# A change to a kernel

A Trainium2 kernel in Tile for eight cores. Each change is traced through the code before it is run; then its result is given, and at the end why.

## The inputs

From the reference program:

~~~python
kernel_name = 'mk_adaln_d1_jaxref_r4_ee8f5a'
_drawn_inputs = setup_float32
def setup_float32(seed: int=0):
    np.random.seed(seed)
    _w = jnp.asarray
    def _L0_attn_setup():
        import jax, jax.numpy as jnp
        import numpy as np
        DIM = 256
        HEADS = 16
        HEAD_DIM = DIM // HEADS
        SCALE = float(HEAD_DIM ** (-0.25))
        ROPE_BASE = 10000.0
        def apply_rope(x):
            B, N, H, D = x.shape
            half = D // 2
            inv_freq = 1.0 / ROPE_BASE ** (jnp.arange(half, dtype=jnp.float32) / half)
            freqs = jnp.arange(N, dtype=jnp.float32)[:, None] * inv_freq[None, :]
            cos = jnp.cos(freqs)[None, :, None, :].astype(x.dtype)
            sin = jnp.sin(freqs)[None, :, None, :].astype(x.dtype)
            x1, x2 = (x[..., :half], x[..., half:])
            return jnp.concatenate([x1 * cos - x2 * sin, x1 * sin + x2 * cos], axis=-1)
        key = jax.random.key(0)
        k1, k2, k3 = jax.random.split(key, 3)
        x = jax.random.normal(k1, (4, 1024, DIM), dtype=jnp.float32)
        w_qkv = jax.random.normal(k2, (DIM, 3 * DIM), dtype=jnp.float32) * 0.02
        w_out = jax.random.normal(k3, (DIM, DIM), dtype=jnp.float32) * 0.02
        return {'x': x, 'w_qkv': w_qkv, 'w_out': w_out}
    _L0_attn_in = _L0_attn_setup()
    def _L0_ffn_setup():
        import jax, jax.numpy as jnp
        import numpy as np
        B, S, D, H, E = (2, 512, 256, 1024, 8)
        key = jax.random.key(0)
        k0, k1, k2, k3 = jax.random.split(key, 4)
        x = jax.random.normal(k0, (B, S, D), dtype=jnp.float32)
        router_w = jax.random.normal(k1, (E, D), dtype=jnp.float32) * 0.02
        w1 = jax.random.normal(k2, (E, D, H), dtype=jnp.float32) * 0.02
        w2 = jax.random.normal(k3, (E, H, D), dtype=jnp.float32) * 0.02
        return {'x': x, 'router_w': router_w, 'w1': w1, 'w2': w2}
    _L0_ffn_in = _L0_ffn_setup()
    _L0_c = _w((lambda *s: np.random.randn(*s).astype(np.float32) * 0.05)(8, 256))
    _L0_wmod = _w((lambda *s: np.random.randn(*s).astype(np.float32) * 0.05)(256, 6 * 256) * 256 ** (-0.5))
    _d = {'L0_attn_x': _L0_attn_in['x'], 'L0_attn_w_qkv': _L0_attn_in['w_qkv'], 'L0_attn_w_out': _L0_attn_in['w_out'], 'L0_ffn_router_w': _L0_ffn_in['router_w'], 'L0_ffn_w1': _L0_ffn_in['w1'], 'L0_ffn_w2': _L0_ffn_in['w2'], 'L0_c': _L0_c, 'L0_wmod': _L0_wmod}
    _x0 = _d['L0_attn_x']
    _d['L0_attn_x'] = jax.random.normal(jax.random.fold_in(jax.random.key(0), 1), (8, 512, 256), dtype=_x0.dtype)
    del _x0
    return _d
def setup_float32(seed=0):
    import zlib
    import numpy as np
    out = dict(_drawn_inputs(seed))
    spreads = {}
    factors = {'L0_attn_w_qkv': 8.0,
     'L0_attn_w_out': 8.0,
     'L0_ffn_router_w': 3.299,
     'L0_ffn_w1': 2.946,
     'L0_ffn_w2': 2.867,
     'L0_c': 2.839,
     'L0_wmod': 2.832}
    for name, (base, spread) in spreads.items():
        noise = np.random.default_rng([zlib.crc32(name.encode()), seed]).standard_normal(out[name].shape)
        drawn = base * np.exp(spread * noise) if base else spread * noise
        out[name] = jnp.asarray(drawn.astype(out[name].dtype))
    for name, factor in factors.items():
        out[name] = (out[name] * factor).astype(out[name].dtype)
    return out
def setup_inputs():
    return {k: jnp.asarray(v).astype(jnp.bfloat16) for k, v in setup_float32(0).items()}
~~~

## The kernel

This version passes the check below. Parts that the changes do not touch are left out, as marked.

~~~python
import contextlib
import numpy as np
import concourse.bass as bass
import concourse.tile as tile
from concourse import mybir
from concourse.kernels.custom_comms.operand import get_peer_info
from concourse.libnrt import PhysicalAddress, logical_to_physical_core_id
F32 = mybir.dt.float32
I32 = mybir.dt.int32
U32 = mybir.dt.uint32
BF16 = mybir.dt.bfloat16
ALU = mybir.AluOpType
ACT = mybir.ActivationFunctionType
AX = mybir.AxisListType
P = 128
NT = 4
H = 16
E = 8
# ... lines 19 to 39 stand in the diff
def _consts():
    import ml_dtypes
    p = np.arange(P)
    cols = {}
    cols["ident"] = np.eye(P)
    cols["tri"] = (p[:, None] <= p[None, :]).astype(np.float32)
    cols["tris"] = (p[:, None] < p[None, :]).astype(np.float32)
    cols["ones"] = np.ones((P, P))
    cols["kident"] = -1000 * np.eye(P)
    cols["iota"] = np.broadcast_to(np.arange(CAP)[None, :], (P, CAP))
    bd = np.zeros((P, 8, 17))
    for h in range(8):
        bd[16 * h : 16 * h + 16, h, :] = 1
    cols["bd"] = bd.reshape(P, 136)
    inv = 1.0 / 10000.0 ** (np.arange(8, dtype=np.float32) / 8)
    fr = np.arange(512, dtype=np.float32)[:, None] * inv[None, :].astype(np.float32)
    co, si = 0.5 * np.cos(fr), 0.5 * np.sin(fr)
# ... lines 57 to 59 left out
    cols = {k: cols[k] for k in ("ident", "ones", "cos", "sin", "bd", "tri", "tris", "kident", "iota")}
# ... lines 61 to 79 left out
    return cb, off, cf, foff
def kernel(tc, ins, outs):
    nc = tc.nc
    x_d = ins["L0_attn_x"][0]
    c_d = ins["L0_c"]
    out_d = outs[0]
    cb_np, off, cf_np, foff = _consts()
    cb_d = nc.inline_tensor(cb_np, name="kconst_b")
# ... lines 88 to 94 stand in the diff
        xv = x_d.rearrange("(i p) d -> p i d", p=P)
        nc.sync.dma_start(out=xb[:, 0:2], in_=xv[:, 0:2])
        ccol = wp.tile([P, 2], BF16, name="ccol")
        nc.scalar.dma_start(out=ccol[:], in_=c_d[0, :].rearrange("(k p) -> p k", p=P))
        cb = wp.tile([P, cb_np.shape[1]], BF16, name="cb")
        nc.gpsimd.dma_start(out=cb[:, 0:256], in_=cb_d[:, 0:256])
        nc.sync.dma_start(out=xb[:, 2:4], in_=xv[:, 2:4])
        wm = fr.tile([P, 2, 1536], BF16, name="wm")
        wmv = ins["L0_wmod"].rearrange("(k p) n -> p k n", p=P)
        nc.sync.dma_start(out=wm[:, :, 0:512], in_=wmv[:, :, 0:512])
        wqkv = fr.tile([P, 2, 768], BF16, name="wqkv")
# ... lines 106 to 109 left out
        cf = wp.tile([P, cf_np.shape[1]], F32, name="cf")
        nc.gpsimd.dma_start(out=cf[:], in_=cf_d[:, :])
        nc.sync.dma_start(out=wm[:, :, 512:1536], in_=wmv[:, :, 512:1536])
        wo = fr.tile([P, 2, 256], BF16, name="wo")
        nc.sync.dma_start(out=wo[:], in_=ins["L0_attn_w_out"].rearrange("(k p) n -> p k n", p=P))
        rw = wp.tile([E, 256], BF16, name="rw")
        nc.sync.dma_start(out=rw[:], in_=ins["L0_ffn_router_w"][:, :])
        w1 = wp.tile([P, E, 2, 1024], BF16, name="w1")
        w2 = wp.tile([P, E, 8, 256], BF16, name="w2")
# ... lines 119 to 126 left out
        qT = fr.tile([P, 2, 512], BF16, name="qT")
        kE = fr.tile([P, 2, 512], BF16, name="kE")
        kO = fr.tile([P, 2, 512], BF16, name="kO")
        hT = fr.tile([P, 2, 512], BF16, name="hT")
        vx = [fr.tile([P, H, 17], BF16, name=f"vx{i}") for i in range(NT)]
        for i in range(NT):
            nc.gpsimd.memset(vx[i][:, :, 16:17], 1.0)
        eps = wp.tile([P, 1], F32, name="eps")
# ... lines 135 to 141 stand in the diff
        wog = fr.tile([P, 2, 256], BF16, name="wog")
        mv1 = fr.tile([P, NT, 2], F32, name="mv1")
        mv2 = fr.tile([P, NT, 2], F32, name="mv2")
        rs1 = fr.tile([P, NT], F32, name="rs1")
        rs2 = fr.tile([P, NT], F32, name="rs2")
        lg = wp.tile([P, NT, E], F32, name="lg")
        mx = wp.tile([P, NT, 8], F32, name="mx")
        m2 = wp.tile([P, NT, 8], F32, name="m2")
        mk = wp.tile([P, NT, E], F32, name="mk")
        sel = wp.tile([P, NT, E], BF16, name="sel")
        pc = wp.tile([P, NT, 2 * E], F32, name="pc")
        pos, cw = pc[:, :, 0:E], pc[:, :, E : 2 * E]
# ... lines 154 to 160 stand in the diff
        Pm = wp.tile([P, NT, E, CAP], BF16, name="Pm")
        tt = {}
# ... lines 163 to 175 stand in the diff
                return fn
            V, A, G, M = nc.vector, nc.scalar, nc.gpsimd, nc.tensor
            sil = wp.tile([P, 2], F32, name="sil")
            silh = wp.tile([P, 2], BF16, name="silh")
            sill = wp.tile([P, 2], F32, name="sill")
            en = wp.tile([P, 2], F32, name="en")
            silR = fr.tile([P, 2, 2, P], BF16, name="silR")
            @op
            def en0():
                A.activation(out=en[:], in_=ccol[:], func=ACT.Exp, scale=-1.0)
            @op
            def si1():
                V.tensor_scalar(en[:], en[:], 1.0, None, ALU.add)
            @op
            def si2():
                V.reciprocal(en[:], en[:])
            @op
            def si3():
                V.tensor_tensor(sil[:], en[:], ccol[:], ALU.mult)
            @op
            def si4():
                V.tensor_copy(silh[:], sil[:])
            @op
            def sl():
                V.tensor_tensor(sill[:], sil[:], silh[:], ALU.subtract)
            @op
            def sr():
# ... lines 203 to 205 left out
            def mod_mm(pair):
                t = pmm.tile([P, 4], F32, name="mc_ps", tag="mm")
                tt["mc", pair] = t
                for vi in range(2):
                    v = (0, 1, 3, 4)[2 * pair + vi]
                    for dh in range(2):
                        for k in range(2):
                            M.matmul(
                                t[:, 2 * vi + dh : 2 * vi + dh + 1],
                                lhsT=wm[:, k, v * 256 + dh * P : v * 256 + dh * P + P],
# ... lines 216 to 219 left out
            def mod_out(pair):
                t = tt["mc", pair]
                V.tensor_scalar(mcol[:, 2 * pair + 1], t[:, 2:4], 1.0, None, ALU.add)
                V.tensor_copy(mcol[:, 2 * pair], t[:, 0:2])
            for pair in range(2):
                ops[f"mc{pair}"] = lambda pair=pair: mod_mm(pair)
                ops[f"mo{pair}"] = lambda pair=pair: mod_out(pair)
            gab = fr.tile([P, 256], F32, name="gab")
            gs = fr.tile([P, 256], F32, name="gs")
            gc = wp.tile([P, 256], F32, name="gc")
            gs1 = wp.tile([P, 256], F32, name="gs1")
            gab1 = wp.tile([P, 256], F32, name="gab1")
            def gate_mm(gi, pool, tag):
# ... lines 233 to 235 left out
                for hl in range(2):
                    for k in range(2):
                        M.matmul(
# ... lines 239 to 246 left out
            def gp():
                gate_mm(0, pmm, "mm")
            @op
            def ga():
                A.activation(out=gab[:], in_=tt["g", 0][:], func=ACT.Abs, scale=2.0)
            @op
            def gsg():
                V.tensor_scalar(gs[:], tt["g", 0][:], 0.0, 0.5, ALU.is_ge, ALU.subtract)
            @op
            def gb():
                V.scalar_tensor_tensor(gB[:, 0], gab[:], 0.5, gs[:], ALU.max, ALU.mult)
            @op
            def gp1():
                gate_mm(1, pS, "S")
            @op
            def gc1():
                A.copy(gc[:], tt["g", 1][:])
                A.activation(out=gab1[:], in_=tt["g", 1][:], func=ACT.Abs, scale=2.0)
            def gate1():
                V.tensor_scalar(gs1[:], gc[:], 0.0, 0.5, ALU.is_ge, ALU.subtract)
                V.scalar_tensor_tensor(gB[:, 1], gab1[:], 0.5, gs1[:], ALU.max, ALU.mult)
            for k in range(2):
                ops[f"wo{k}"] = lambda k=k: G.tensor_tensor(wog[:, k], wo[:, k], gB[:, 0], ALU.mult)
            @op
            def rt():
                t = tt["r", 0] = ptr.tile([P, 2, E], BF16, name="r_ps", tag="tr")
                for k in range(2):
                    M.transpose(t[:, k, :], rw[:, k * P : k * P + P], C("ident")[0:E, 0:E])
            @op
            def rc():
                V.tensor_copy(rwT[:], tt["r", 0][:])
            @op
            def rsc():
                for k in range(2):
                    V.tensor_scalar(rwS[:, k], rwT[:, k], mcol[:, 3, k : k + 1], None, ALU.mult)
            @op
            def rb():
                t = tt["b", 0] = ptr.tile([1, 2, E], F32, name="b_ps", tag="tr")
# ... lines 285 to 291 stand in the diff
                V.tensor_copy(brow[:], tt["b", 0][:])
            @op
            def rb2():
                t = tt["b", 1] = ptr.tile([P, 2, E], F32, name="b2_ps", tag="tr")
                M.matmul(
                    t[:].rearrange("p a b -> p (a b)"),
                    lhsT=onesf[0:1, :],
                    rhs=brow[:].rearrange("p a b -> p (a b)"),
                    start=True,
                    stop=True,
# ... lines 302 to 308 stand in the diff
            def aggr(key, mv, i):
                V.bn_aggr(mv[:, i, :], tt["st" + key, i][:])
            def rstd1(key, mv, i):
                t = T("lnv" + key, [P, 1], F32, ("lnv" + key, i))
                A.activation(out=t[:], in_=mv[:, i, 1:2], func=ACT.Ln, bias=eps[:])
            def rstd2(key, rs, i):
                A.activation(out=rs[:, i : i + 1], in_=tt["lnv" + key, i][:], func=ACT.Exp, scale=-0.5)
            def tile_ops(i):
                tsl = slice(i * P, i * P + P)
                state = {"first": True, "left": 4}
                def zs():
                    stats("1", i, xb[:, i, :])
                def zm():
                    aggr("1", mv1, i)
                def zl():
                    rstd1("1", mv1, i)
                def zr():
                    rstd2("1", rs1, i)
                def z():
                    t = T("z1", [P, 256], BF16, ("z1", i))
                    V.tensor_scalar(t[:], xb[:, i, :], mv1[:, i, 0:1], rs1[:, i : i + 1], ALU.subtract, ALU.mult)
                def tp():
                    t = tt["tp", i] = ptr.tile([P, 2, P], BF16, name="t_ps", tag="tr")
                    for k in range(2):
                        M.transpose(t[:, k, :], tt["z1", i][:, k * P : k * P + P], C("ident"))
                def ha():
                    V.tensor_scalar(
                        hT[:, 0, tsl], tt["tp", i][:, 0, :], mcol[:, 1, 0:1], mcol[:, 0, 0:1], ALU.mult, ALU.add
                    )
                def haa():
                    A.activation(
                        out=hT[:, 0, tsl],
                        in_=tt["tp", i][:, 0, :],
# ... lines 342 to 345 left out
                def hbv():
                    V.tensor_scalar(
                        hT[:, 1, tsl], tt["tp", i][:, 1, :], mcol[:, 1, 1:2], mcol[:, 0, 1:2], ALU.mult, ALU.add
                    )
                def hb():
                    A.activation(
                        out=hT[:, 1, tsl],
                        in_=tt["tp", i][:, 1, :],
# ... lines 354 to 357 left out
                def qk():
                    t = tt["qk", i] = pmm.tile([P, 512], F32, name="qk_ps", tag="mm")
                    for k in range(2):
                        M.matmul(t[:], lhsT=hT[:, k, tsl], rhs=wqkv[:, k, 0:512], start=(k == 0), stop=(k == 1))
                def qkb():
                    t = T("qkb", [P, 32, 2, 8], BF16, ("qkb", i))
                    A.copy(t[:].rearrange("p a b c -> p (a b c)"), tt["qk", i][:])
                def v():
                    t = tt["v", i] = pmm.tile([P, 256], F32, name="v_ps", tag="mm")
                    for k in range(2):
                        M.matmul(t[:], lhsT=hT[:, k, tsl], rhs=wqkv[:, k, 512:768], start=(k == 0), stop=(k == 1))
                def vc():
                    A.copy(vx[i][:, :, 0:16], tt["v", i][:].rearrange("p (h d) -> p h d", d=16))
                def vcv():
                    V.tensor_copy(vx[i][:, :, 0:16], tt["v", i][:].rearrange("p (h d) -> p h d", d=16))
                def t1(V=V):
                    cosb = C("cos")[:, i * 16 : i * 16 + 16].unsqueeze(1).broadcast_to([P, 32, 16])
                    t = T("t1", [P, 32, 16], BF16, ("t1", i))
                    V.tensor_tensor(t[:], tt["qkb", i][:].rearrange("p a b c -> p a (b c)"), cosb, ALU.mult)
                def rot(hf, eng):
                    if ("t2", i) not in tt:
                        T("t2", [P, 32, 2, 8], BF16, ("t2", i))
                    sinb = C("sin")[:, i * 16 + 8 * hf : i * 16 + 8 * hf + 8].unsqueeze(1).broadcast_to([P, 32, 8])
                    eng.tensor_tensor(tt["t2", i][:, :, hf], tt["qkb", i][:, :, 1 - hf], sinb, ALU.mult)
                def ta():
                    rot(0, G)
                def tb():
                    rot(1, G)
                def tva():
                    rot(0, V)
                def tvb():
                    rot(1, V)
                def zz(V=V):
                    a = tt["t1", i][:].rearrange("p a b -> p (a b)")
                    V.tensor_tensor(a, a, tt["t2", i][:].rearrange("p a b c -> p (a b c)"), ALU.add)
                def ex():
                    t = T("ex", [P, 512], BF16, ("ex", i))
                    A.activation(out=t[:], in_=tt["t1", i][:].rearrange("p a b -> p (a b)"), func=ACT.Exp)
                def rl():
                    a = tt["t1", i][:].rearrange("p a b -> p (a b)")
                    V.tensor_scalar(tt["t2", i][:].rearrange("p a b c -> p (a b c)"), a, 0.0, None, ALU.max)
                def rla():
                    a = tt["t1", i][:].rearrange("p a b -> p (a b)")
                    A.activation(out=tt["t2", i][:].rearrange("p a b c -> p (a b c)"), in_=a, func=ACT.Relu)
                def em():
                    V.tensor_scalar(tt["ex", i][:], tt["ex", i][:], 1.0, None, ALU.min)
                def ph(V=V):
                    e = tt["ex", i]
                    V.tensor_tensor(e[:], e[:], tt["t2", i][:].rearrange("p a b c -> p (a b c)"), ALU.add)
                def st():
                    for half in range(2):
                        M.matmul(
                            st_ps[:, half, :],
                            lhsT=tt["ex", i][:, 256 + half * P : 256 + half * P + P],
# ... lines 412 to 414 left out
                            skip_group_check=True,
                        )
                def bd():
                    t = T("bd", [P, 2, 136], BF16, ("bd", i))
                    V.tensor_tensor(t[:], st_ps[:], C("bd").unsqueeze(1).broadcast_to([P, 2, 136]), ALU.mult)
                def kt():
                    t = tt["k", i] = ptr.tile([P, 2, P], BF16, name="k_ps", tag="tr")
                    for k in range(2):
                        M.transpose(t[:, k, :], tt["ex", i][:, 256 + k * P : 256 + k * P + P], C("ident"))
                def qt():
                    t = tt["q", i] = ptr.tile([P, 2, P], BF16, name="q_ps", tag="tr")
                    for k in range(2):
                        M.transpose(t[:, k, :], tt["ex", i][:, k * P : k * P + P], C("ident"))
                def qc():
                    A.copy(qT[:, :, tsl], tt["q", i][:])
                def qcv():
                    V.tensor_copy(qT[:, :, tsl], tt["q", i][:])
                def ke():
                    V.tensor_scalar(kE[:, :, tsl], tt["k", i][:], Fc("me"), None, ALU.mult)
                def ko():
                    V.tensor_scalar(kO[:, :, tsl], tt["k", i][:], Fc("mo"), None, ALU.mult)
                def kea():
                    A.activation(out=kE[:, :, tsl], in_=tt["k", i][:], func=ACT.Copy, scale=Fc("me"))
                def koa():
                    A.activation(out=kO[:, :, tsl], in_=tt["k", i][:], func=ACT.Copy, scale=Fc("mo"))
                def S(h):
                    for j in (2 * h, 2 * h + 1):
                        tt["S", i, j] = pS.tile([P, 4, P], F32, name="S", tag="S")
                    for idx in range(4):
                        half, par = idx // 2, idx % 2
                        for j in (2 * h, 2 * h + 1):
                            M.matmul(
                                tt["S", i, j][:, idx, :],
# ... lines 448 to 452 left out
                def mv_(j):
                    sm = tt["sm", i, j] = fs.tile([P, 4, P], BF16, name="sm", bufs=10)
                    V.tensor_tensor(
                        sm[:], tt["S", i, j][:], C("tri").unsqueeze(1).broadcast_to([P, 4, P]), ALU.mult
                    )
                def ma(j):
                    sm = tt["sm", i, j] = fs.tile([P, 4, P], BF16, name="sm", bufs=10)
                    A.copy(sm[:], tt["S", i, j][:])
                def mg(j):
                    sm = tt["sm", i, j]
                    G.affine_select(
# ... lines 464 to 471 left out
                def vi():
# ... lines 473 to 475 left out
                    for half in range(2):
                        M.matmul(
                            t[:, half * 8 : half * 8 + 8, :].rearrange("p a b -> p (a b)"),
                            lhsT=qT[:, half, tsl],
                            rhs=tt["bd", i - 1][:, half, :],
                            start=(half == 0),
                            stop=False,
                            skip_group_check=True,
                        )
                    state["first"] = False
                def av(j):
                    state["left"] -= 1
                    for idx in range(4):
                        half, par = idx // 2, idx % 2
                        h = half * 8 + 2 * j + par
                        M.matmul(
# ... lines 492 to 496 left out
                            skip_group_check=True,
                        )
                        state["first"] = False
                def dn():
                    t = T("dn", [P, H], F32, ("dn", i))
                    V.tensor_scalar(t[:], tt["o", i][:, :, 16], 1e-6, None, ALU.max)
                def dr():
                    t = tt["dn", i]
                    V.reciprocal(t[:], t[:])
                def ob():
                    o = T("ob", [P, 256], BF16, ("ob", i))
                    V.tensor_tensor(
                        o[:].rearrange("p (h d) -> p h d", d=16),
                        tt["o", i][:, :, 0:16],
                        tt["dn", i][:].unsqueeze(2).broadcast_to([P, H, 16]),
                        ALU.mult,
                    )
                def ot():
                    t = tt["ot", i] = ptr.tile([P, 2, P], BF16, name="ot_ps", tag="tr")
                    for k in range(2):
                        M.transpose(t[:, k, :], tt["ob", i][:, k * P : k * P + P], C("ident"))
                def oc():
                    t = T("oT", [P, 2, P], BF16, ("oT", i))
                    A.copy(t[:], tt["ot", i][:])
                def ocv():
                    t = T("oT", [P, 2, P], BF16, ("oT", i))
                    V.tensor_copy(t[:], tt["ot", i][:])
                def a():
                    t = tt["a", i] = pmm.tile([P, 256], F32, name="a_ps", tag="mm")
                    M.matmul(t[:], lhsT=C("ident"), rhs=xb[:, i, :], start=True, stop=False)
                    for k in range(2):
                        M.matmul(t[:], lhsT=tt["oT", i][:, k, :], rhs=wog[:, k, :], start=False, stop=(k == 1))
                def xc():
                    A.copy(x1[:, i, :], tt["a", i][:])
                def xcv():
                    V.tensor_copy(x1[:, i, :], tt["a", i][:])
                def xs():
                    stats("2", i, tt["a", i][:])
                def xm():
                    aggr("2", mv2, i)
                def xl():
                    rstd1("2", mv2, i)
                def xr():
                    rstd2("2", rs2, i)
# ... lines 541 to 550 stand in the diff
                def z2a():
                    A.activation(
                        out=z2b[:, i], in_=x1[:, i], func=ACT.Identity, scale=rs2[:, i : i + 1], bias=tt["nm", i][:]
                    )
                def zt():
                    t = tt["zt", i] = ptr.tile([P, 2, P], F32, name="zt_ps", tag="tr")
                    for dh in range(2):
                        dsl = slice(dh * P, dh * P + P)
                        M.matmul(t[:, dh], lhsT=xb[:, i, dsl], rhs=C("ident"), start=True, stop=False)
                        for k in range(2):
                            M.matmul(
                                t[:, dh], lhsT=wog[:, k, dsl], rhs=tt["oT", i][:, k, :], start=False, stop=(k == 1)
                            )
                def zc():
                    t = T("zT", [P, 2, P], F32, ("zT", i))
                    A.copy(t[:], tt["zt", i][:])
                def zcv():
                    t = T("zT", [P, 2, P], F32, ("zT", i))
                    V.tensor_copy(t[:], tt["zt", i][:])
                def l():
                    t = tt["l", i] = pmm.tile([P, E], F32, name="l_ps", tag="mm")
                    for k in range(2):
# ... lines 573 to 584 stand in the diff
                    )
                def ty():
                    V.tensor_copy(m2[:, i, 0:2], mx[:, i, 0:2])
                def tm():
                    V.match_replace(mk[:, i], m2[:, i], lg[:, i], 3.0e38)
                def ts():
                    V.tensor_scalar(sel[:, i], mk[:, i], 2.9e38, None, ALU.is_ge)
                def pp():
                    t = tt["pp", i] = pmm.tile([P, E], F32, name="pos_ps", tag="mm")
                    for j in range(i + 1):
                        M.matmul(
                            t[:],
                            lhsT=C("tris") if j == i else C("ones"),
                            rhs=sel[:, j],
                            start=(j == 0),
                            stop=False,
                        )
# ... lines 602 to 615 stand in the diff
                for h in range(2):
                    ops[f"S.{i}.{h}"] = lambda h=h: S(h)
                for j in range(4):
                    for n, fn in (("mv", mv_), ("ma", ma), ("mg", mg), ("av", av)):
# ... lines 620 to 630 stand in the diff
                        mybir.EngineType.PE,
                        mybir.EngineType.DVE,
                        mybir.EngineType.Activation,
                        mybir.EngineType.Pool,
                    }
                )
            )
            for name in ORDER.split():
                ops[name]()
        es.close()
        bp = es.enter_context(tc.sbuf_pool(name="bp", bufs=1, reuse_waits="tile"))
        posB = bp.tile([P, E, 512], BF16, name="posB")
        cwB = bp.tile([P, E, 512], BF16, name="cwB")
        posB2 = bp.tile([P, 4, 512], BF16, name="posB2")
        cwB2 = bp.tile([P, 4, 512], BF16, name="cwB2")
        mine = bp.tile([P, NT, 256], BF16, name="mine")
        every = [bp.tile([P, 7, 256], BF16, name=f"every{i}") for i in range(NT)]
        ysb = bp.tile([P, 12, 256], BF16, name="ysb")
        PT = bp.tile([P, 12, 512], BF16, name="PT")
        ss = wp.tile([P, NT], F32, name="ss")
        pcr = wp.tile([2 * E, 512], BF16, name="pcr")
# ... lines 652 to 681 stand in the diff
                for dh in range(2):
                    if dh == 1 and e == 0:
                        A.activation(
                            out=xe[:, dh],
                            in_=src[dh],
                            func=ACT.Identity,
                            scale=mcol[:, 3, dh : dh + 1],
                            bias=mcol[:, 2, dh : dh + 1],
                        )
                        continue
                    V.tensor_scalar(
                        xe[:, dh], src[dh], mcol[:, 3, dh : dh + 1], mcol[:, 2, dh : dh + 1], ALU.mult, ALU.add
                    )
            def up(e):
                ht = hts[e] = sp.tile([P, 8, CAP], BF16, name="ht", bufs=4)
                for mp in range(4):
                    h_ps = ph.tile([P, 2, CAP], F32, name="h_ps", tag="h_ps")
                    for mm in range(2):
                        m = mp * 2 + mm
                        for k in range(2):
                            M.matmul(
                                h_ps[:, mm],
                                lhsT=w1[:, e, k, m * P : m * P + P],
                                rhs=xes[e][:, k],
# ... lines 706 to 709 left out
            def down(e):
                y_ps = py.tile([P, 256], F32, name="y_ps", tag="y")
                for m in range(8):
                    M.matmul(y_ps[:], lhsT=hts[e][:, m, 0:P], rhs=w2[:, e, m], start=(m == 0), stop=(m == 7))
                V.tensor_tensor(ysb[:, e], y_ps[:], gB[:, 1], ALU.mult)
            def down_pair(g):
                y2_ps = py.tile([P, 256], F32, name="y2_ps", tag="y")
                for m in range(8):
                    for hf in range(2):
                        M.matmul(
                            y2_ps[64 * hf : 64 * hf + 64, :],
                            lhsT=hts[2 * g + hf][:, m, P:CAP],
# ... lines 722 to 725 left out
                V.tensor_tensor(ysb[:, 8 + g], y2_ps[:], gB[:, 1], ALU.mult)
            def place(s, X=V):
# ... lines 728 to 730 left out
                X.tensor_tensor(PT[:, s], eq[:], cbb, ALU.mult)
            def rows():
                t = py.tile([2 * E, 512], F32, name="row_ps", tag="y")
                for i in range(NT):
                    M.transpose(t[:, i * P : i * P + P], pc[:, i], Fc("identf"))
                A.copy(pcr[:], t[:])
                nc.sync.dma_start(out=pcd[:, :], in_=pcr[:])
            def spread():
                for k, (main, pair) in enumerate(((posB, posB2), (cwB, cwB2))):
                    nc.sync.dma_start(
                        out=main[:].rearrange("p e t -> p (e t)"),
                        in_=pcd[k * E : k * E + E, :].flatten().partition_broadcast(P),
                    )
                    pv = pcd[k * E : k * E + E, :].rearrange("(g two) t -> two g t", two=2)
                    for hf in range(2):
                        G.dma_start(out=pair[64 * hf : 64 * hf + 64], in_=pv[hf].partition_broadcast(64))
            cnt = wp.tile([P, E], F32, name="cnt")
            kf = wp.tile([P, E], F32, name="kf")
# ... lines 749 to 755 stand in the diff
                V.tensor_scalar(kf[:], cnt[:], float(CAP), None, ALU.is_gt)
                V.scalar_tensor_tensor(kf[:], cnt[:], float(CAP + P), kf[:], ALU.is_gt, ALU.add)
                V.scalar_tensor_tensor(kf[:], cnt[:], float(CAP + 2 * P), kf[:], ALU.is_gt, ALU.add)
                V.tensor_reduce(ks[:], kf[:], AX.X, ALU.add)
                V.tensor_copy(ki[:], ks[:])
            def overflow():
                trips = nc.values_load(ki[0:1, 0:1], min_val=0, max_val=24)
                with tc.If(trips > 0):
                    left = ov.tile([P, E], F32, name="left")
                    V.tensor_scalar(left[:], cnt[:], float(CAP), None, ALU.subtract)
                    posx = ov.tile([P, NT, E], F32, name="posx")
                    V.tensor_scalar(posx[:], pos, float(CAP), None, ALU.subtract)
# ... lines 768 to 774 left out
                    yo = ov.tile([P, 256], BF16, name="yo")
                    with tc.For_i(0, trips):
                        V.max(top[:], left[:])
                        V.max_index(idx[:], top[:], left[:])
                        e = nc.values_load(idx[0:1, 0:1], min_val=0, max_val=E - 1)
                        one = bass.ds(e, 1)
                        for i in range(NT):
                            V.tensor_scalar(G1[:, i], C("iota")[:, 0:P], posx[:, i, one], None, ALU.is_equal)
# ... lines 783 to 789 stand in the diff
                                    t[:, dh],
                                    lhsT=z2b[:, i, dh * P : dh * P + P],
                                    rhs=G1[:, i],
                                    start=(i == 0),
                                    stop=(i == NT - 1),
                                )
                        for dh in range(2):
                            V.tensor_scalar(
# ... lines 798 to 804 stand in the diff
                                    M.matmul(
                                        t[:, mm],
                                        lhsT=w1[:, one, k, m * P : m * P + P].rearrange("p a b -> p (a b)"),
                                        rhs=xo[:, k],
                                        start=(k == 0),
# ... lines 810 to 816 stand in the diff
                                lhsT=ho[:, m],
                                rhs=w2[:, one, m].rearrange("p a b -> p (a b)"),
                                start=(m == 0),
# ... lines 820 to 831 stand in the diff
                                    lhsT=GT[:, (2 * h + i) * P : (2 * h + i + 1) * P],
                                    rhs=yo[:],
                                    start=True,
                                    stop=True,
                                )
                            V.tensor_tensor(x1[:, 2 * h : 2 * h + 2], x1[:, 2 * h : 2 * h + 2], t[:], ALU.add)
# ... lines 838 to 844 stand in the diff
            up(0)
            V.tensor_tensor(cw, el[:], sel[:], ALU.mult)
            affine(1)
            V.tensor_reduce(ss[:], cw, AX.X, ALU.add)
            V.scalar_tensor_tensor(ss[:], zsum[:], 1e-9, ss[:], ALU.mult, ALU.add)
            V.reciprocal(ss[:], ss[:])
            V.tensor_tensor(cw, cw, ss[:].unsqueeze(2).broadcast_to([P, NT, E]), ALU.mult)
            build_p(2)
            up(1)
            gather(2)
# ... lines 855 to 859 left out
            for ev in every:
                G.memset(ev[:], 0.0)
            for s in (8, 1, 9, 10, 11):
                place(s, G)
            places = ([], [], [], [0, 2], [3], [4, 5], [6, 7], [])
            for e in range(E):
                down(e)
                if e + 3 < E:
                    gather(e + 3)
# ... lines 869 to 880 left out
                    overflow()
            for i in range(NT):
                acc = ph.tile([P, 256], F32, name="acc", tag="h_ps")
                slots = [0, 1, 2, 3, 4, 5, 6, 8, 9, 10, 7, 11]
                for s in slots:
                    M.matmul(
                        acc[:], lhsT=PT[:, s, i * P : i * P + P], rhs=ysb[:, s], start=(s == 0), stop=(s == 11)
# ... lines 888 to 893 stand in the diff
                first = arm.logical - rank
                pas = [
                    PhysicalAddress.from_phys(
                        logical_to_physical_core_id(first + r, arm.node_id_4, trn_type="TRN2"), node_id=arm.node_id_4
                    )
                    for r in range(8)
                ]
# ... lines 901 to 920 left out
        es.close()
~~~

## The check

Each version is built for the chip and then run in the instruction-level simulator with its race detector on. The run must end, and the outputs must be finite and agree with the reference within bounds. A version can fail by a data race, a semaphore race, a deadlock, NaN or inf, wrong values, a read of memory that it has not written, or a refusal by the build. The simulator fills memory that was never written with NaN and refuses most reads of bytes that still belong to an earlier tile. Tile gives a tile its slot at its first write; tiles of one tag take their slots in the order in which the code first writes them, while other ready work may be reordered; a deadlock over slots is found when the kernel is built. The race detector takes semaphore waits and drains, with what follows from them, as order. Queue order serves between TensorE's matmuls and transposes, except in the row-tile case below; on another engine it does not order a compute instruction's write after an earlier compute instruction's read, whatever the distance. It also counts as data races, when nothing orders them, two engines on one PSUM bank and 32-partition quadrant, reads included; two matmuls from different row tiles of one tiling mode into one bank and quadrant; and two Pool instructions in which different Q7 cores both read or both write the same 16 partitions, the cores being counted from each operand's start partition. A wait on an engine's compute instruction covers its earlier compute instructions. Most reads of SBUF or PSUM bytes last written under another tensor's name are refused, padding included.

## Change 1, to the kernel above

~~~diff
--- before.py
+++ after.py
@@ -19,21 +19,21 @@
 CAP = 192
 MESH = ("core_a", "core_b", "hbm")
 ORDER = """
-en0 si1 zs.0 si2 zm.0 si3 zl.0 si4 zs.2 zr.0 zm.2 z.0 mc0 zl.2 zs.3 tp.0 zr.2 mo0 zm.3 ha.0 zl.3 z.2 zr.3
-zs.1 hb.0 tp.2 zm.1 z.3 qk.0 zl.1 ha.2 hbv.2 zr.1 tp.3 z.1 qkb.0 qk.2 hbv.3 ha.3 ta.0 t1.0 tp.1 qk.3 qkb.2
-ha.1 sl tvb.0 hb.1 v.0 ta.2 tvb.2 zz.0 qkb.3 qk.1 vcv.0 ex.0 t1.2 t1g.3 v.3 tvb.3 qkb.1 em.0 v.2 rl.0 vc.3
-rt tvb.1 v.1 t1g.1 vc.2 tva.1 sr mc1 rc ph.0 mo1 kt.0 rsc st.0 zzg.2 qt.0 zz.1 koa.0 gp qcv.0 kea.0 rl.1
-bd.0 ex.1 ta.3 S.0.0 gsg ex.2 rb em.1 zzg.3 ph.1 ma.0.0 em.2 ma.0.1 kt.1 rr rl.2 qt.1 ke.1 mg.0.0 vc.1 S.0.1
-qcv.1 ex.3 ko.1 st.1 phg.2 vi.0 mv.0.2 av.0.0 ma.0.3 vi.1 rb2 ga em.3 rla.3 S.1.1 bd.1 mg.0.3 kt.2 rbc
-mv.1.3 ma.1.2 st.2 qt.2 mg.0.1 av.0.3 kea.2 av.0.2 ph.3 mg.1.2 S.1.0 qc.2 gb koa.2 av.1.3 av.0.1 mv.1.1
-ma.1.0 wo1 av.1.2 qt.3 kt.3 dn.0 qc.3 mg.1.0 S.2.0 dr.0 kea.3 ob.0 av.1.1 vi.2 ma.2.0 mv.2.1 wo0 av.1.0 ot.0
-koa.3 dn.1 mg.2.0 S.2.1 dr.1 oc.0 ob.1 av.2.1 a.0 ma.2.2 mv.2.3 ot.1 av.2.0 xs.0 mg.2.2 S.3.0 oc.1 xm.0
-av.2.3 xcv.0 zt.1 ma.3.1 mv.3.0 av.2.2 xl.0 zt.0 mg.3.1 xr.0 dn.2 dr.2 nm.0 S.3.1 ob.2 zc.0 a.1 c2.0 zcv.1
-ma.3.2 bd.2 l.0 ma.3.3 xs.1 mg.3.2 z2a.0 xcv.1 ot.2 mg.3.3 vi.3 lb.0 xm.1 av.3.0 oc.2 tx.0 av.3.1 ty.0 xl.1
-av.3.2 tm.0 av.3.3 ng.0 xr.1 a.2 ts.0 el.0 dn.3 nm.1 dr.3 pp.0 zt.2 ob.3 xc.2 ps.0 ot.3 xs.2 zc.2 l.1 oc.3
-xm.2 z2.1 xl.2 c2.1 pm.0.0 a.3 xr.2 lb.1 nm.2 tx.1 zt.3 z2a.2 xs.3 l.2 ng.1 ty.1 xm.3 zc.3 tm.1 xcv.3 xl.3
-ts.1 c2.2 xr.3 l.3 w w el.1 lb.2 nm.3 tx.2 z2a.3 ng.2 ty.2 c2.3 pp.1 w w w w tm.2 el.2 gp1 lb.3 ts.2 tx.3
-ps.1 ty.3 pp.2 w w w w w w tm.3 ng.3 gc1 ts.3 ps.2 pm.1.0 pp.3 pm.2.0 el.3 ps.3 pm.3.0
+en0 si1 zs.1 si2 si3 zm.1 zs.2 zl.1 si4 zm.2 zr.1 zs.0 mc0 zl.2 z.1 zr.2 mo0 tp.1 zm.0 z.2 zl.0 hbv.1 tp.2
+ha.1 zr.0 z.0 hb.2 qk.1 zs.3 haa.2 zm.3 sl tp.0 qk.2 qkb.1 hbv.0 ha.0 zl.3 v.1 tb.1 t1.1 zr.3 qkb.2 qk.0
+tva.1 vcv.1 sr zzg.1 tvb.2 mc1 t1.2 v.0 z.3 rt mo1 ta.2 qkb.0 tp.3 rc rl.1 rsc haa.3 t1.0 gp tb.0 hb.3 tva.0
+ex.1 zzg.2 qk.3 gsg vc.0 em.1 rb ga ph.1 qkb.3 zzg.0 v.3 rl.2 rr ex.2 qt.1 gb kt.1 qcv.1 v.2 kea.1 em.2 ta.3
+rb2 rl.0 koa.1 ph.2 vc.3 tb.3 vcv.2 S.1.1 ex.0 rsx rbc qt.2 t1g.3 mv.1.2 ma.1.3 kt.2 qc.2 em.0 kea.2 S.1.0
+ph.0 koa.2 zzg.3 mv.1.0 kt.0 ma.1.1 st.0 qt.0 kea.0 bd.0 S.2.0 mg.1.3 rl.3 ex.3 st.1 vi.1 mv.2.0 wo0 av.1.0
+ma.2.1 av.1.3 av.1.2 em.3 qc.0 mg.1.1 bd.1 S.2.1 koa.0 ph.3 vi.2 mg.2.1 mv.2.3 ma.2.2 av.1.1 qt.3 av.2.0 wo1
+kt.3 qc.3 dn.1 S.0.0 dr.1 kea.3 ob.1 mg.2.2 av.2.3 av.2.1 ma.0.1 mv.0.0 st.2 vi.0 ot.1 koa.3 av.2.2 bd.2
+mg.0.1 S.0.1 oc.1 dn.2 av.0.0 dr.2 a.1 mv.0.2 ma.0.3 av.0.1 zt.1 xs.1 mg.0.3 ob.2 av.0.2 xc.1 S.3.0 xm.1
+zc.1 ot.2 av.0.3 mv.3.1 ma.3.0 l.1 xl.1 dn.0 oc.2 mg.3.0 dr.0 xr.1 S.3.1 ob.0 z2g.1 zt.2 lb.1 ma.3.3 tx.1
+mv.3.2 a.2 zc.2 ng.1 mg.3.3 ty.1 el.1 ot.0 tm.1 vi.3 xs.2 av.3.1 oc.0 av.3.2 av.3.3 xm.2 xc.2 ts.1 av.3.0
+zt.0 xl.2 dn.3 xr.2 dr.3 a.0 ob.3 z2g.2 zc.0 ot.3 xs.0 l.0 ocv.3 xm.0 xcv.0 xl.0 a.3 xr.0 zt.3 lb.0 z2g.0
+xs.3 l.2 xm.3 zc.3 tx.0 ty.0 xl.3 ng.0 tm.0 el.0 ts.0 l.3 lb.2 xr.3 xc.3 tx.2 ty.2 ng.2 z2g.3 tm.2 pp.1 pp.0
+gp1 el.2 lb.3 ps.1 tx.3 ps.0 ts.2 ty.3 pm.0.0 ng.3 pp.2 pmg.1.0 tm.3 gc1 ga.0 ts.3 ps.2 pm.2.0 pp.3 el.3
+ga.1 ps.3 pm.3.0 ga.2 ga.3
 """
 def input_shard_spec():
     return {"L0_attn_x": (MESH, None, None), "L0_c": (MESH, None)}
@@ -88,7 +88,7 @@
     cf_d = nc.inline_tensor(cf_np, name="kconst_f")
     pcd = nc.dram_tensor("pcd", [2 * E, 512], BF16)
     with tc.sbuf_pool(name="w", bufs=1) as wp, tc.sbuf_pool(name="s", bufs=2) as sp:
-        es, es2 = contextlib.ExitStack(), contextlib.ExitStack()
+        es, es2, es3 = contextlib.ExitStack(), contextlib.ExitStack(), contextlib.ExitStack()
         fr = es.enter_context(tc.sbuf_pool(name="fr", bufs=1))
         fs = es.enter_context(tc.sbuf_pool(name="fs", bufs=2))
         xb = fr.tile([P, NT, 256], BF16, name="xb")
@@ -135,7 +135,9 @@
         nc.vector.memset(eps[:], 1e-5)
         x1 = wp.tile([P, NT, 256], F32, name="x1")
         z2b = wp.tile([P, NT, 256], BF16, name="z2b")
-        onesf = fr.tile([P, P], F32, name="onesf")
+        mean_w = fr.tile([P, 1], F32, name="mean_w")
+        nc.gpsimd.memset(mean_w[:], 1.0 / 256)
+        onesf = fr.tile([1, P], F32, name="onesf")
         nc.gpsimd.memset(onesf[:], 1.0)
         mcol = wp.tile([P, 4, 2], F32, name="mcol")
         gB = wp.tile([P, 2, 256], F32, name="gB")
@@ -154,7 +156,7 @@
         nc.vector.memset(m2[:], -3.0e38)
         rwT = wp.tile([P, 2, E], F32, name="rwT")
         rwS = wp.tile([P, 2, E], F32, name="rwS")
-        rbias = wp.tile([P, 2, E], F32, name="rbias")
+        rbias = wp.tile([P, E], F32, name="rbias")
         neg = wp.tile([P, NT], F32, name="neg")
         el = wp.tile([P, NT, E], F32, name="el")
         zsum = wp.tile([P, NT], F32, name="zsum")
@@ -163,13 +165,31 @@
         def T(name, shape, dt, key):
             tt[key] = fr.tile(shape, dt, name=name + "_" + str(key[1]))
             return tt[key]
+        ptr = es3.enter_context(tc.psum_pool(name="ptr", bufs=2, reuse_waits="tile"))
+        pst = es3.enter_context(tc.psum_pool(name="pst", bufs=1, reuse_waits="tile"))
+        xes = {}
+        def gather(e, tiles=range(NT)):
+            if e not in xes:
+                t = ptr.tile([P, 2, CAP], F32, name="xe_ps", tag="tr")
+                xes[e] = [t[:, 0], t[:, 1]]
+                if e == 0:
+                    u = pst.tile([P, CAP], F32, name="xe0_ps", tag="x")
+                    xes[e][1] = u[:]
+            for i in tiles:
+                for dh in range(2):
+                    nc.tensor.matmul(
+                        xes[e][dh],
+                        lhsT=z2b[:, i, dh * P : dh * P + P],
+                        rhs=Pm[:, i, e],
+                        start=(i == 0 and (dh == 0 or e == 0)),
+                        stop=(i == NT - 1),
+                        skip_group_check=True,
+                    )
         with (
             tc.psum_pool(name="pmm", bufs=3) as pmm,
-            tc.psum_pool(name="ptr", bufs=2) as ptr,
             tc.psum_pool(name="pS", bufs=2) as pS,
-            tc.psum_pool(name="pst", bufs=1) as pst,
         ):
-            st_ps = pst.tile([P, 2, 136], F32, name="st_ps")
+            st_ps = pst.tile([P, 2, 136], F32, name="st_ps", tag="x")
             ops = {}
             def op(fn):
                 ops[fn.__name__] = fn
@@ -285,7 +305,7 @@
                 for k in range(2):
                     M.matmul(t[:, 0], lhsT=mcol[:, 2, k : k + 1], rhs=rwT[:, k], start=(k == 0), stop=(k == 1))
                 for k in range(2):
-                    M.matmul(t[:, 1], lhsT=onesf[:, 0:1], rhs=rwS[:, k], start=(k == 0), stop=(k == 1))
+                    M.matmul(t[:, 1], lhsT=mean_w[:], rhs=rwS[:, k], start=(k == 0), stop=(k == 1))
             brow = fr.tile([1, 2, E], F32, name="brow")
             @op
             def rr():
@@ -302,7 +322,10 @@
                 )
             @op
             def rbc():
-                V.tensor_copy(rbias[:], tt["b", 1][:])
+                V.tensor_copy(rbias[:], tt["b", 1][:, 0])
+            @op
+            def rsx():
+                V.tensor_tensor(rwS[:], rwS[:], tt["b", 1][:, 1:2].broadcast_to([P, 2, E]), ALU.subtract)
             def stats(key, i, src):
                 t = T("bst" + key, [P, 6], F32, ("st" + key, i))
                 V.bn_stats(t[:], src)
@@ -541,10 +564,7 @@
                 def nm():
                     t = T("nm", [P, 1], F32, ("nm", i))
                     V.tensor_scalar(t[:], mv2[:, i, 0:1], rs2[:, i : i + 1], -1.0, ALU.mult, ALU.mult)
-                def c2():
-                    t = T("c2", [P, E], F32, ("c2", i))
-                    V.scalar_tensor_tensor(t[:], rbias[:, 1], tt["nm", i][:], rbias[:, 0], ALU.mult, ALU.add)
-                def z2():
+                def z2(V=V):
                     V.tensor_scalar(
                         z2b[:, i], x1[:, i], mv2[:, i, 0:1], rs2[:, i : i + 1], ALU.subtract, ALU.mult
                     )
@@ -573,12 +593,12 @@
                         M.matmul(t[:], lhsT=tt["zT", i][:, k], rhs=rwS[:, k], start=(k == 0), stop=(k == 1))
                 def lb():
                     V.scalar_tensor_tensor(
-                        lg[:, i], tt["l", i][:], rs2[:, i : i + 1], tt["c2", i][:], ALU.mult, ALU.add
+                        lg[:, i], tt["l", i][:], rs2[:, i : i + 1], rbias[:], ALU.mult, ALU.add
                     )
                 def tx():
                     V.max(mx[:, i], lg[:, i])
                 def ng():
-                    V.tensor_scalar(neg[:, i : i + 1], mx[:, i, 0:1], -1.0, None, ALU.mult)
+                    G.tensor_scalar(neg[:, i : i + 1], mx[:, i, 0:1], -1.0, None, ALU.mult)
                 def el_():
                     A.activation(
                         out=el[:, i], in_=lg[:, i], func=ACT.Exp, bias=neg[:, i : i + 1], accum_out=zsum[:, i : i + 1]
@@ -602,14 +622,14 @@
                     M.matmul(t[:], lhsT=C("kident"), rhs=sel[:, i], start=False, stop=True)
                 def ps():
                     V.tensor_scalar(pos[:, i], tt["pp", i][:], 1000.0, None, ALU.add)
-                def pm(e):
+                def pm(e, V=V):
                     V.tensor_scalar(Pm[:, i, e, :], C("iota"), pos[:, i, e : e + 1], None, ALU.is_equal)
                 one = dict(
                     zs=zs, zm=zm, zl=zl, zr=zr, z=z, tp=tp, ha=ha, haa=haa, hb=hb, hbv=hbv, qk=qk, qkb=qkb, v=v, vc=vc, vcv=vcv, rla=rla, ocv=ocv, zcv=zcv,
                     t1=t1, ta=ta, tb=tb, tva=tva, tvb=tvb, zz=zz, ex=ex, rl=rl, em=em, ph=ph, st=st, bd=bd, kt=kt, qt=qt,
                     qc=qc, qcv=qcv, ke=ke, kea=kea, ko=ko, koa=koa, vi=vi, dn=dn, dr=dr, ob=ob, ot=ot, oc=oc, a=a, xc=xc, xcv=xcv,
-                    xs=xs, xm=xm, xl=xl, xr=xr, z2=z2, nm=nm, c2=c2, zt=zt, zc=zc, l=l, lb=lb, tx=tx, ty=ty, tm=tm, ts=ts,
-                    pp=pp, ps=ps, z2a=z2a, t1g=lambda: t1(G), zzg=lambda: zz(G), phg=lambda: ph(G), ng=ng, el=el_,
+                    xs=xs, xm=xm, xl=xl, xr=xr, z2=z2, nm=nm, zt=zt, zc=zc, l=l, lb=lb, tx=tx, ty=ty, tm=tm, ts=ts,
+                    pp=pp, ps=ps, z2a=z2a, z2g=lambda: z2(G), t1g=lambda: t1(G), zzg=lambda: zz(G), phg=lambda: ph(G), ng=ng, el=el_,
                 )
                 for n, fn in one.items():
                     ops[f"{n}.{i}"] = fn
@@ -620,11 +640,14 @@
                         ops[f"{n}.{i}.{j}"] = lambda fn=fn, j=j: fn(j)
                 for e in range(2):
                     ops[f"pm.{i}.{e}"] = lambda e=e: pm(e)
+                    ops[f"pmg.{i}.{e}"] = lambda e=e: pm(e, G)
             for i in range(NT):
                 tile_ops(i)
             def wm_():
                 M.matmul(st_ps[:, 0, 0:P], lhsT=C("ident"), rhs=C("ones"), start=True, stop=True)
             ops["w"] = wm_
+            for i in range(NT):
+                ops[f"ga.{i}"] = lambda i=i: gather(0, [i])
             es2.enter_context(
                 tc.manual_schedule(
                     engines={
@@ -652,30 +675,12 @@
         with (
             tc.psum_pool(name="py", bufs=2, reuse_waits="tile") as py,
             tc.psum_pool(name="ph", bufs=3, reuse_waits="tile") as ph,
-            tc.psum_pool(name="pg", bufs=2, reuse_waits="tile") as pg,
-            tc.psum_pool(name="px", bufs=1, reuse_waits="tile") as px,
             tc.sbuf_pool(name="ov", bufs=1, reuse_waits="tile") as ov,
         ):
-            xes, hts = {}, {}
+            hts = {}
             def build_p(e):
                 for i in range(NT):
                     V.tensor_scalar(Pm[:, i, e, :], C("iota"), pos[:, i, e : e + 1], None, ALU.is_equal)
-            def gather(e):
-                t = pg.tile([P, 2, CAP], F32, name="xe_ps")
-                xes[e] = [t[:, 0], t[:, 1]]
-                if e == 0:
-                    u = px.tile([P, CAP], F32, name="xe0_ps", tag="x")
-                    xes[e][1] = u[:]
-                for i in range(NT):
-                    for dh in range(2):
-                        M.matmul(
-                            xes[e][dh],
-                            lhsT=z2b[:, i, dh * P : dh * P + P],
-                            rhs=Pm[:, i, e],
-                            start=(i == 0 and (dh == 0 or e == 0)),
-                            stop=(i == NT - 1),
-                            skip_group_check=True,
-                        )
             def affine(e):
                 src = xes[e]
                 xe = xes[e] = sp.tile([P, 2, CAP], BF16, name="xe", bufs=3)
@@ -749,7 +754,7 @@
             ks = wp.tile([P, 1], F32, name="ks")
             ki = wp.tile([P, 1], I32, name="ki")
             def count_overflow():
-                t = px.tile([P, E], F32, name="cnt_ps", tag="x")
+                t = pst.tile([P, E], F32, name="cnt_ps", tag="x")
                 for i in range(NT):
                     M.matmul(t[:], lhsT=C("ones"), rhs=sel[:, i], start=(i == 0), stop=(i == NT - 1))
                 V.tensor_copy(cnt[:], t[:])
@@ -783,7 +788,7 @@
                             V.tensor_scalar(
                                 G2[:, i], C("iota")[:, 0:P], posx[:, i, one], cw[:, i, one], ALU.is_equal, ALU.mult
                             )
-                        t = px.tile([P, 2, P], F32, name="xo_ps", tag="x")
+                        t = pst.tile([P, 2, P], F32, name="xo_ps", tag="x")
                         for dh in range(2):
                             for i in range(NT):
                                 M.matmul(
@@ -798,7 +803,7 @@
                                 xo[:, dh], t[:, dh], mcol[:, 3, dh : dh + 1], mcol[:, 2, dh : dh + 1], ALU.mult, ALU.add
                             )
                         for mp in range(4):
-                            t = px.tile([P, 2, P], F32, name="ho_ps", tag="x")
+                            t = pst.tile([P, 2, P], F32, name="ho_ps", tag="x")
                             for mm in range(2):
                                 m = mp * 2 + mm
                                 for k in range(2):
@@ -810,7 +815,7 @@
                                         stop=(k == 1),
                                     )
                             A.activation(out=ho[:, 2 * mp : 2 * mp + 2], in_=t[:], func=ACT.Gelu)
-                        t = px.tile([P, 256], F32, name="yo_ps", tag="x")
+                        t = pst.tile([P, 256], F32, name="yo_ps", tag="x")
                         for m in range(8):
                             M.matmul(
                                 t[:],
@@ -820,12 +825,12 @@
                                 stop=(m == 7),
                             )
                         V.tensor_tensor(yo[:], t[:], gB[:, 1], ALU.mult)
-                        t = px.tile([P, 512], F32, name="gt_ps", tag="x")
+                        t = pst.tile([P, 512], F32, name="gt_ps", tag="x")
                         for i in range(NT):
                             M.transpose(t[:, i * P : i * P + P], G2[:, i], Fc("identf"))
                         V.tensor_copy(GT[:], t[:])
                         for h in range(2):
-                            t = px.tile([P, 2, 256], F32, name="ao_ps", tag="x")
+                            t = pst.tile([P, 2, 256], F32, name="ao_ps", tag="x")
                             for i in range(2):
                                 M.matmul(
                                     t[:, i],
@@ -838,7 +843,6 @@
                         V.tensor_scalar(posx[:, :, one], posx[:, :, one], float(P), None, ALU.subtract)
                         V.tensor_scalar(left[:, one], left[:, one], float(P), None, ALU.subtract)
             A.preload_act_table_set("gelu_and_others")
-            gather(0)
             build_p(1)
             affine(0)
             gather(1)
@@ -888,6 +892,7 @@
                     )
                 V.tensor_tensor(mine[:, i], acc[:], x1[:, i], ALU.add)
         es2.close()
+        es3.close()
         with tc.collective(replica_groups=[list(range(8))], shared_outs=[ev[:] for ev in every], sems=NT) as cc:
             for arm in tc.SwitchCoreId(engines=[mybir.EngineType.Pool]):
                 rank = arm.logical % 8
~~~

### Trace

1. The hunks in order.
 - ORDER is rewritten: tile 1 leads, `rsx`, `z2g.*`, `pmg.1.0` and `ga.0` to `ga.3` are new, and `nm.*`, `c2.*` and `w` are gone.
 - A third stack `es3` is made.
 - `mean_w` [P,1] is new, and `onesf` shrinks to [1,P].
 - `rbias` becomes [P,E].
 - `ptr` and `pst` open on `es3` before `pmm` and `pS`. `gather` moves there with an argument `tiles`, and `st_ps` takes tag "x".
 - `rb` uses `mean_w`; `rbc` copies one half; `rsx` centres `rwS`.
 - `c2` goes, `z2` and `pm` take an engine, `lb` adds `rbias`, and `ng` moves to Pool.
 - `pg` and `px` go; their users take `ptr` tag "tr" and `pst` tag "x".
 - The later `gather(0)` goes, and `es3.close()` follows `es2.close()`.

2. PSUM space. The first phase has `ptr` 2, `pst` 1, `pmm` 3 and `pS` 2, which is 8 banks. The second has `ptr` 2, `pst` 1, `py` 2 and `ph` 3, again 8. The largest "x" tile is `gt_ps`, 512 x 4 = 2048 B, one bank. The largest "tr" tile is `xe_ps`, 2 x 192 x 4 = 1536 B. The space fits.

3. Pool nesting. `pmm` and `pS` open after `ptr` and `pst` and close first, so the PSUM pools nest. `es.close()` frees `fr` and `fs` while `es3` is open, but those are SBUF pools and `es3` holds only PSUM ones. No printed line shows a rule that ties the two memories together. A little risk stays here.

4. Tag "tr", two slots: as a sufficient test, tile n is taken to need every reader of n-2 earlier in ORDER. The sequence is tp.1, tp.2, tp.0, rt, tp.3, rb, qt.1, kt.1, rb2, qt.2, kt.2, kt.0, qt.0, qt.3, kt.3, ot.1, zt.1, ot.2, zt.2, ot.0, zt.0, ot.3, zt.3, xe0.
 - First trips: tp.0 needs `hbv.1 ha.1`, both earlier. rt needs `hb.2 haa.2`; tp.3 needs `hbv.0 ha.0`; rb needs `rc`.
 - Middle: kt.1 needs `rr`; rb2 needs `qcv.1`; qt.2 needs `kea.1 koa.1`; kt.2 needs `rsx rbc`; kt.0 needs `qc.2`; qt.0 needs `kea.2 koa.2`; qt.3 needs `kea.0 koa.0`; kt.3 needs `qc.0`; ot.1 needs `qc.3`; zt.1 needs `kea.3 koa.3`. All stand earlier.
 - Last: zt.0 needs `zc.2`, ot.3 needs `oc.0`, zt.3 needs `zc.0`, xe0 needs `ocv.3`, and then gather(1) needs `zc.3`. Every one is in place.

5. Tag "mm", three slots (where `vi` allocates is left out; taking the worse case, this tag): mc0, qk.1, qk.2, v.1, qk.0, mc1, v.0, gp, qk.3, v.3, v.2, o.1, o.2, o.0, a.1, l.1, a.2, o.3, a.0, l.0, a.3, l.2, l.3, pp.1, pp.0, pp.2, pp.3.
 - By the same test with n-3, v.2 needs gp's readers `gsg ga`, earlier.
 - a.3 needs `dn.3 ob.3`; l.2 needs `xs.0 xcv.0`; pp.1 needs `xs.3 xc.3`; pp.0 needs `lb.2`; pp.2 needs `lb.3`; pp.3 needs `ps.1`. No wait points forward.

6. Tag "S", two slots. The pairs are S.1.1, S.1.0, S.2.0, S.2.1, S.0.0, S.0.1, S.3.0, S.3.1. Before each, the preceding pair's mv and ma have been issued, for example `mv.1.2 ma.1.3` before S.1.0 and `mv.2.3 ma.2.2` before S.0.0. gp1 follows both reads of S.3.1. For `sm` with 10 buffers, the same sufficient test asks av.1.2 for the eleventh tile (mv.0.2) and av.2.1 for the sixteenth (mv.3.2); both come earlier. No cycle over slots.

7. Is the running state still in tile order? The order is st.0, bd.0, st.1, bd.1, st.2, bd.2, with vi.1 after bd.0, vi.2 after bd.1 and vi.3 after bd.2. Each dn.i follows its four av: for tile 1 they are 0, 3, 2, 1, then dn.1. Tile 3's `av.3.0` comes before dn.3. Masks hold as well: every `ma` has its `mg` before the matching `av`, among them ma.0.1, ma.0.3, ma.3.0 and ma.3.3.

8. Producers before readers for the rest. `t2` halves are complete before zz: tb.1/tva.1, ta.2/tvb.2, tb.0/tva.0, ta.3/tb.3. `wo0` and `wo1` follow gb and precede a.1. `sl` and `sr` precede gp. `si4` precedes mc0; its rhs is left out.

9. Router arithmetic. Does the loss of `c2` change the logits? Before: rs(x·w) − rs·mu·sum(w) + bias. Now `brow[1]` is sum(w)/256, since 1/256 is exact, and `rsx` subtracts it from all 256 weights. So x·w' = x·w − mu·sum(w), because x sums to 256·mu. Multiplying by rs and adding `rbias` gives the same value up to fp32 rounding. `rsx` comes after rb's reads and before l.1, the first product. `tt["b", 1][:, 1:2]` is [P,1,8], broadcast to [P,2,8], and it is the one PSUM input. The one row `onesf[0:1, :]` is written. Values agree. Whether a left-out line reads other rows of `onesf` is not visible.

10. New Pool work. `ng`, `z2g` and `pmg` read and write only SBUF (`mx`, `neg`, `x1`, `mv2`, `rs2`, `z2b`, `cb`, `pos`, `Pm`), so the Trainium skill's PSUM ban for GpSimd in "PSUM — Partial Sum Buffer" is kept. All start at partition 0, so the cores keep the same 16 partitions each. ng.i precedes el.i on ACT for all four, and z2g.i follows xc.i or xcv.i and xr.i. Cross-engine edges are drawn from the tile accesses.

11. Early gather. ga.0 follows pm.0.0, ga.1 follows pmg.1.0, ga.2 follows pm.2.0, ga.3 follows pm.3.0, and z2g.3 precedes ga.0. Could pp.3 between ga.0 and ga.1 break the open sums? It writes another bank. The two halves of e = 0 are in separate banks (`t` and `u`), each with one start at i = 0. For e ≥ 1 both halves share a bank, with only dh = 0 starting; dh = 1 finds its bits cleared and overwrites, as that page states. `u` takes `st_ps`'s slot after bd.2, and no `w` writes `st_ps` later.

12. Second phase. gather(2) reuses xe0's slot after affine(0), and `cnt_ps` needs affine(0)'s ACT read of `u`. affine(0) has V reading the "tr" bank and ACT the "x" bank, so there is no shared bank. `py` and `ph` now lie over `pmm` and `pS`, whose last readers (ps.*, gc1) are known accesses. The removed call `gather(0)` leaves `xes[0]` filled by ga.*, which affine(0) uses.

13. Weighing. No fault was followed to a failure. The riskiest new access is `xe0_ps` in the bank of `st_ps` while the first phase runs; the place of `bd.2` before `ga.0`, and the absence of `w` from ORDER, close it. What remains is the interleaved closing of SBUF and PSUM stacks and the left-out lines. The forecast is that the version should pass.

Verdict before the run: it passes the check (chance of passing: 87 in 100).

### Result

The version passed the check.

## Why change 1 passed

A near version deadlocked:

~~~text
concourse.bass_interp.DeadlockException: Deadlock detected!
Tile xe0_ps_831 (needed by I-833, InstMatmult from kernel.py::180) is waiting for a slot of tag 'x' of pool 'pst' (bufs=1); all of that tag's slots are held by st_ps_198.
If the tiles on a line above must be live at the same time, raise bufs= for their tag or give some of them another tag.
Core 0, ins I-834, InstMatmult from kernel.py::647 deadlocked waiting for instruction I-833, InstMatmult from kernel.py::180 to start in instruction I-834
Core 0, ins I-835, InstMatmult from kernel.py::647 deadlocked waiting for instruction I-834, InstMatmult from kernel.py::647 to start in instruction I-835
[cut]
~~~

From that version to this one (the hunks that bear on the fault; 2 others are left out):

~~~diff
--- before.py
+++ after.py
@@ -20,19 +20,19 @@
 MESH = ("core_a", "core_b", "hbm")
 ORDER = """
-en0 si1 zs.1 zs.0 zs.2 zm.0 zm.2 si2 zl.2 si3 si4 zm.1 zr.2 sl mc0 zl.1 z.2 zr.1 mo0 zl.0 tp.2 z.1 zr.0 sr
-hbv.2 tp.1 ha.2 hbv.1 qk.2 ha.1 z.0 zs.3 tp.0 qkb.2 qk.1 zm.3 ha.0 zl.3 tvb.2 ta.2 mc1 zr.3 t1.2 hb.0 v.1
-z.3 qkb.1 rt mo1 tp.3 zz.2 vc.1 qk.0 tb.1 hbv.3 ex.2 tva.1 ha.3 t1g.1 v.0 rl.2 qkb.0 em.2 qk.3 rc ph.2 vc.0
-t1.0 tb.0 kt.2 qkb.3 zz.1 qt.2 v.3 kea.2 ta.0 qcv.2 gp t1.3 ex.1 tvb.3 ta.3 zz.0 v.2 koa.2 em.1 ex.0 rl.1
-zzg.3 S.2.1 ph.1 ma.2.2 rl.0 kt.1 em.0 qt.1 rsc ma.2.3 mg.2.2 ke.1 qc.1 rl.3 S.2.0 ko.1 ga mg.2.3 ph.0 vc.2
-rb ma.2.0 mv.2.1 kt.0 vc.3 st.0 rr mg.2.0 gsg kea.0 S.1.1 bd.0 koa.0 rb2 mv.1.3 ma.1.2 st.1 qt.0 ex.3 vi.1
-bd.1 mg.1.2 S.1.0 gb qc.0 vi.2 em.3 av.2.0 ma.1.0 wo0 vi.0 av.2.2 ph.3 av.2.3 ma.1.1 av.2.1 rbc av.1.2 rsx
-mg.1.0 av.1.3 dn.2 qt.3 dr.2 S.0.0 ob.2 qc.3 mg.1.1 av.1.0 mv.0.1 ma.0.0 ot.2 wo1 kt.3 av.1.1 st.2 ocv.2
-koa.3 S.0.1 mg.0.0 dn.1 kea.3 dr.1 av.0.1 ob.1 zt.2 ma.0.3 mv.0.2 ot.1 a.2 zc.2 mg.0.3 bd.2 oc.1 S.3.1 xs.2
-av.0.3 av.0.0 mv.3.2 ma.3.3 av.0.2 zt.1 xc.2 dn.0 mg.3.3 S.3.0 dr.0 xm.2 ob.0 a.1 xl.2 ma.3.1 mv.3.0 ot.0
-xr.2 vi.3 xs.1 av.3.2 mg.3.1 oc.0 av.3.0 av.3.3 xm.1 a.0 zcv.1 xl.1 xcv.1 av.3.1 xr.1 zt.0 xs.0 z2g.1 dn.3
-xm.0 l.1 xc.0 dr.3 ob.3 zc.0 xl.0 z2.2 ot.3 xr.0 l.0 lb.1 z2g.0 oc.3 tx.1 ty.1 tm.1 a.3 ts.1 ng.1 lb.0 el.1
-tx.0 zt.3 xs.3 ng.0 el.0 l.2 xm.3 zcv.3 xl.3 ty.0 xr.3 tm.0 xc.3 l.3 ts.0 lb.2 z2g.3 tx.2 ty.2 tm.2 pp.0
-pp.1 w w w w gp1 lb.3 ps.1 ng.2 tx.3 ts.2 pmg.1.0 ty.3 el.2 ps.0 pp.2 ga.0 w w w w w tm.3 gc1 ts.3 ps.2 ng.3
-pp.3 ga.1 ga.2 pm.2.0 pmg.0.0 el.3 ps.3 pm.3.0
+en0 si1 zs.1 si2 si3 zm.1 zs.2 zl.1 si4 zm.2 zr.1 zs.0 mc0 zl.2 z.1 zr.2 mo0 tp.1 zm.0 z.2 zl.0 hbv.1 tp.2
+ha.1 zr.0 z.0 hb.2 qk.1 zs.3 haa.2 zm.3 sl tp.0 qk.2 qkb.1 hbv.0 ha.0 zl.3 v.1 tb.1 t1.1 zr.3 qkb.2 qk.0
+tva.1 vcv.1 sr zzg.1 tvb.2 mc1 t1.2 v.0 z.3 rt mo1 ta.2 qkb.0 tp.3 rc rl.1 rsc haa.3 t1.0 gp tb.0 hb.3 tva.0
+ex.1 zzg.2 qk.3 gsg vc.0 em.1 rb ga ph.1 qkb.3 zzg.0 v.3 rl.2 rr ex.2 qt.1 gb kt.1 qcv.1 v.2 kea.1 em.2 ta.3
+rb2 rl.0 koa.1 ph.2 vc.3 tb.3 vcv.2 S.1.1 ex.0 rsx rbc qt.2 t1g.3 mv.1.2 ma.1.3 kt.2 qc.2 em.0 kea.2 S.1.0
+ph.0 koa.2 zzg.3 mv.1.0 kt.0 ma.1.1 st.0 qt.0 kea.0 bd.0 S.2.0 mg.1.3 rl.3 ex.3 st.1 vi.1 mv.2.0 wo0 av.1.0
+ma.2.1 av.1.3 av.1.2 em.3 qc.0 mg.1.1 bd.1 S.2.1 koa.0 ph.3 vi.2 mg.2.1 mv.2.3 ma.2.2 av.1.1 qt.3 av.2.0 wo1
+kt.3 qc.3 dn.1 S.0.0 dr.1 kea.3 ob.1 mg.2.2 av.2.3 av.2.1 ma.0.1 mv.0.0 st.2 vi.0 ot.1 koa.3 av.2.2 bd.2
+mg.0.1 S.0.1 oc.1 dn.2 av.0.0 dr.2 a.1 mv.0.2 ma.0.3 av.0.1 zt.1 xs.1 mg.0.3 ob.2 av.0.2 xc.1 S.3.0 xm.1
+zc.1 ot.2 av.0.3 mv.3.1 ma.3.0 l.1 xl.1 dn.0 oc.2 mg.3.0 dr.0 xr.1 S.3.1 ob.0 z2g.1 zt.2 lb.1 ma.3.3 tx.1
+mv.3.2 a.2 zc.2 ng.1 mg.3.3 ty.1 el.1 ot.0 tm.1 vi.3 xs.2 av.3.1 oc.0 av.3.2 av.3.3 xm.2 xc.2 ts.1 av.3.0
+zt.0 xl.2 dn.3 xr.2 dr.3 a.0 ob.3 z2g.2 zc.0 ot.3 xs.0 l.0 ocv.3 xm.0 xcv.0 xl.0 a.3 xr.0 zt.3 lb.0 z2g.0
+xs.3 l.2 xm.3 zc.3 tx.0 ty.0 xl.3 ng.0 tm.0 el.0 ts.0 l.3 lb.2 xr.3 xc.3 tx.2 ty.2 ng.2 z2g.3 tm.2 pp.1 pp.0
+gp1 el.2 lb.3 ps.1 tx.3 ps.0 ts.2 ty.3 pm.0.0 ng.3 pp.2 pmg.1.0 tm.3 gc1 ga.0 ts.3 ps.2 pm.2.0 pp.3 el.3
+ga.1 ps.3 pm.3.0 ga.2 ga.3
 """
 def input_shard_spec():
~~~

The riskiest place is the single slot of tag 'x' in `pst`. `st_ps` holds it first, and `ga.0` asks for it during the first phase, when `gather(0, [0])` makes `xe0_ps` and its dh = 1 matmul writes it first. The slot comes free only after every access to `st_ps`.

In this version the last accesses are `st.2` and then `bd.2`, both well before `ga.0`. No `w` remains in ORDER, so nothing touches `st_ps` afterwards.

The near version had `pp.2 ga.0 w w w w w tm.3`. Each `w` runs `M.matmul(st_ps[:, 0, 0:P], ...)`, a late write to the tile that must be released. `xe0_ps` (I-833) waits for those writes, and under the manual schedule they sit behind I-833 on the tensor queue. The message shows it: the slot is "held by st_ps_198", and I-834, from the `w` line, waits for I-833 to start. Its four `w` before `gp1` precede `ga.0` and form no such cycle.

The message gives the slot facts; the rule that a release depends on all accessors comes from how Tile works, and the order from the code. The move of `ga.3` into ORDER is not what cured it.

The trace in hindsight. The forecast was right. Step 11 decided it: "`u` takes `st_ps`'s slot after bd.2, and no `w` writes `st_ps` later". Step 13 names the same place and the same closing lines, which the near version's message confirms. The slot sequences of steps 4, 5 and 6 recount correctly. Step 5 assumed the tag that `vi` uses, and step 8 left the operand after `si4` open, both because of left-out lines. The result settles the doubts of steps 3 and 13 about closing SBUF and PSUM stacks in interleaved order, and the doubt of step 9 about unseen readers of `onesf`, as far as the build and the simulator check them. A chip run is not run.

To carry over. When a new PSUM tile shares a bufs=1 tag with an older one under a fixed engine order, check that every access to the older tile, warm-up matmuls included, comes before the new tile's first write.
